# A thirteenth table moved to the one-hot lookup, deeper table and id buffers, and Zlow and h1 laid over the lookup's buffers

A Trainium2 kernel in raw Bass, reviewed for correctness before it was run.

## The reference

~~~python
import numpy as np
import jax
import jax.numpy as jnp
def _softmax(x, axis=-1):
    return jax.nn.softmax(x, axis=axis)
def _gelu(x):
    return jax.nn.gelu(x, approximate=True)
def _silu(x):
    return jax.nn.silu(x)
def _sigmoid(x):
    return jax.nn.sigmoid(x)
def _layernorm(x, axis=-1, eps=1e-05):
    m = jnp.mean(x, axis=axis, keepdims=True)
    v = jnp.var(x, axis=axis, keepdims=True)
    return (x - m) / jnp.sqrt(v + eps)
def _scatter_add(tgt, idx, src, axis=0):
    return tgt.at[idx].add(src)
def _segment_sum(src, seg, n):
    return jax.ops.segment_sum(src, seg, n)
kernel_name = 'mk_dlrm_tower_d1_rec_r8_766735'
def setup_inputs(seed: int=0):
    np.random.seed(seed)
    _w = jnp.asarray
    def _rec_inputs():
        import jax
        import jax.numpy as jnp
        _tk = jax.random.key(seed)
        ids = jnp.stack([jax.random.randint(jax.random.fold_in(_tk, 200 + f), (512,), 0, v, jnp.int32) for f, v in enumerate([12500, 125000, 1250, 12500, 1000, 1000, 1000, 12500, 12500, 1250, 12500, 1250, 1000, 1250, 1250, 1250, 1000, 12500, 1250, 12500, 12500, 1250, 1250, 1000, 1250, 1250])], axis=1)
        tbl_0 = 0.05 * jax.random.normal(jax.random.fold_in(_tk, 500 + 0), (12500, 128), jnp.float32)
        tbl_1 = 0.05 * jax.random.normal(jax.random.fold_in(_tk, 500 + 1), (125000, 128), jnp.float32)
        tbl_2 = 0.05 * jax.random.normal(jax.random.fold_in(_tk, 500 + 2), (1250, 128), jnp.float32)
        tbl_3 = 0.05 * jax.random.normal(jax.random.fold_in(_tk, 500 + 3), (12500, 128), jnp.float32)
        tbl_4 = 0.05 * jax.random.normal(jax.random.fold_in(_tk, 500 + 4), (1000, 128), jnp.float32)
        tbl_5 = 0.05 * jax.random.normal(jax.random.fold_in(_tk, 500 + 5), (1000, 128), jnp.float32)
        tbl_6 = 0.05 * jax.random.normal(jax.random.fold_in(_tk, 500 + 6), (1000, 128), jnp.float32)
        tbl_7 = 0.05 * jax.random.normal(jax.random.fold_in(_tk, 500 + 7), (12500, 128), jnp.float32)
        tbl_8 = 0.05 * jax.random.normal(jax.random.fold_in(_tk, 500 + 8), (12500, 128), jnp.float32)
        tbl_9 = 0.05 * jax.random.normal(jax.random.fold_in(_tk, 500 + 9), (1250, 128), jnp.float32)
        tbl_10 = 0.05 * jax.random.normal(jax.random.fold_in(_tk, 500 + 10), (12500, 128), jnp.float32)
        tbl_11 = 0.05 * jax.random.normal(jax.random.fold_in(_tk, 500 + 11), (1250, 128), jnp.float32)
        tbl_12 = 0.05 * jax.random.normal(jax.random.fold_in(_tk, 500 + 12), (1000, 128), jnp.float32)
        tbl_13 = 0.05 * jax.random.normal(jax.random.fold_in(_tk, 500 + 13), (1250, 128), jnp.float32)
        tbl_14 = 0.05 * jax.random.normal(jax.random.fold_in(_tk, 500 + 14), (1250, 128), jnp.float32)
        tbl_15 = 0.05 * jax.random.normal(jax.random.fold_in(_tk, 500 + 15), (1250, 128), jnp.float32)
        tbl_16 = 0.05 * jax.random.normal(jax.random.fold_in(_tk, 500 + 16), (1000, 128), jnp.float32)
        tbl_17 = 0.05 * jax.random.normal(jax.random.fold_in(_tk, 500 + 17), (12500, 128), jnp.float32)
        tbl_18 = 0.05 * jax.random.normal(jax.random.fold_in(_tk, 500 + 18), (1250, 128), jnp.float32)
        tbl_19 = 0.05 * jax.random.normal(jax.random.fold_in(_tk, 500 + 19), (12500, 128), jnp.float32)
        tbl_20 = 0.05 * jax.random.normal(jax.random.fold_in(_tk, 500 + 20), (12500, 128), jnp.float32)
        tbl_21 = 0.05 * jax.random.normal(jax.random.fold_in(_tk, 500 + 21), (1250, 128), jnp.float32)
        tbl_22 = 0.05 * jax.random.normal(jax.random.fold_in(_tk, 500 + 22), (1250, 128), jnp.float32)
        tbl_23 = 0.05 * jax.random.normal(jax.random.fold_in(_tk, 500 + 23), (1000, 128), jnp.float32)
        tbl_24 = 0.05 * jax.random.normal(jax.random.fold_in(_tk, 500 + 24), (1250, 128), jnp.float32)
        tbl_25 = 0.05 * jax.random.normal(jax.random.fold_in(_tk, 500 + 25), (1250, 128), jnp.float32)
        _rk = jax.random.fold_in(_tk, 7)
        r_dense = -0.000520686 + 1.00062 * jax.random.normal(jax.random.fold_in(_rk, 101), (512, 128), jnp.float32)
        W_top1 = 0.0456912 * jax.random.normal(jax.random.fold_in(_tk, 801), (479, 512), jnp.float32)
        W_top2 = 0.0441942 * jax.random.normal(jax.random.fold_in(_tk, 802), (512, 256), jnp.float32)
        W_top3 = 0.0625 * jax.random.normal(jax.random.fold_in(_tk, 803), (256, 1), jnp.float32)
        b_top1 = jnp.zeros((512,), jnp.float32)
        b_top2 = jnp.zeros((256,), jnp.float32)
        return (r_dense, ids, tbl_0, tbl_1, tbl_2, tbl_3, tbl_4, tbl_5, tbl_6, tbl_7, tbl_8, tbl_9, tbl_10, tbl_11, tbl_12, tbl_13, tbl_14, tbl_15, tbl_16, tbl_17, tbl_18, tbl_19, tbl_20, tbl_21, tbl_22, tbl_23, tbl_24, tbl_25, W_top1, b_top1, W_top2, b_top2, W_top3)
    r_dense, ids, tbl_0, tbl_1, tbl_2, tbl_3, tbl_4, tbl_5, tbl_6, tbl_7, tbl_8, tbl_9, tbl_10, tbl_11, tbl_12, tbl_13, tbl_14, tbl_15, tbl_16, tbl_17, tbl_18, tbl_19, tbl_20, tbl_21, tbl_22, tbl_23, tbl_24, tbl_25, W_top1, b_top1, W_top2, b_top2, W_top3 = _rec_inputs()
    def _L0_rec_setup():
        import jax, jax.numpy as jnp
        import numpy as np
        B, NUM_EMBS, D = (2048, 26, 128)
        key = jax.random.key(seed)
        k1, k2 = jax.random.split(key)
        dense = jax.random.normal(k1, (B, D), dtype=jnp.float32)
        embs = jax.random.normal(k2, (B, NUM_EMBS, D), dtype=jnp.float32)
        return {'dense': dense, 'embs': embs}
    _L0_rec_all = _L0_rec_setup()
    _L0_rec_in = {k: v for k, v in _L0_rec_all.items() if k in ()}
    del _L0_rec_all
    return {'r_dense': r_dense, 'ids': ids, 'tbl_0': tbl_0, 'tbl_1': tbl_1, 'tbl_2': tbl_2, 'tbl_3': tbl_3, 'tbl_4': tbl_4, 'tbl_5': tbl_5, 'tbl_6': tbl_6, 'tbl_7': tbl_7, 'tbl_8': tbl_8, 'tbl_9': tbl_9, 'tbl_10': tbl_10, 'tbl_11': tbl_11, 'tbl_12': tbl_12, 'tbl_13': tbl_13, 'tbl_14': tbl_14, 'tbl_15': tbl_15, 'tbl_16': tbl_16, 'tbl_17': tbl_17, 'tbl_18': tbl_18, 'tbl_19': tbl_19, 'tbl_20': tbl_20, 'tbl_21': tbl_21, 'tbl_22': tbl_22, 'tbl_23': tbl_23, 'tbl_24': tbl_24, 'tbl_25': tbl_25, 'W_top1': W_top1, 'b_top1': b_top1, 'W_top2': W_top2, 'b_top2': b_top2, 'W_top3': W_top3}
def reference(r_dense, ids, tbl_0, tbl_1, tbl_2, tbl_3, tbl_4, tbl_5, tbl_6, tbl_7, tbl_8, tbl_9, tbl_10, tbl_11, tbl_12, tbl_13, tbl_14, tbl_15, tbl_16, tbl_17, tbl_18, tbl_19, tbl_20, tbl_21, tbl_22, tbl_23, tbl_24, tbl_25, W_top1, b_top1, W_top2, b_top2, W_top3):
    import jax
    import jax.numpy as jnp
    def _L0_rec_ref(dense, embs):
        import jax, jax.numpy as jnp
        import numpy as np
        B, NUM_EMBS, D = (2048, 26, 128)
        T = jnp.concatenate([dense[:, None, :], embs], axis=1)
        N = T.shape[1]
        Z = jnp.einsum('bnd,bmd->bnm', T, T)
        iu0, iu1 = jnp.triu_indices(N, k=1)
        return Z[:, iu0, iu1]
    e = jnp.stack([tbl_0[ids[:, 0]], tbl_1[ids[:, 1]], tbl_2[ids[:, 2]], tbl_3[ids[:, 3]], tbl_4[ids[:, 4]], tbl_5[ids[:, 5]], tbl_6[ids[:, 6]], tbl_7[ids[:, 7]], tbl_8[ids[:, 8]], tbl_9[ids[:, 9]], tbl_10[ids[:, 10]], tbl_11[ids[:, 11]], tbl_12[ids[:, 12]], tbl_13[ids[:, 13]], tbl_14[ids[:, 14]], tbl_15[ids[:, 15]], tbl_16[ids[:, 16]], tbl_17[ids[:, 17]], tbl_18[ids[:, 18]], tbl_19[ids[:, 19]], tbl_20[ids[:, 20]], tbl_21[ids[:, 21]], tbl_22[ids[:, 22]], tbl_23[ids[:, 23]], tbl_24[ids[:, 24]], tbl_25[ids[:, 25]]], axis=1)
    z = _L0_rec_ref(r_dense, e)
    z = z.reshape(z.shape[0], -1)
    h = jnp.concatenate([z, r_dense], axis=1)
    h = jnp.maximum(h @ W_top1 + b_top1, 0.0)
    h = jnp.maximum(h @ W_top2 + b_top2, 0.0)
    y = h @ W_top3
    return y
_drawn_inputs = setup_inputs
def setup_inputs(seed=0):
    import zlib
    import numpy as np
    out = dict(_drawn_inputs(seed))
    spreads = {'b_top1': (0.0, 0.1), 'b_top2': (0.0, 0.1)}
    factors = {}
    for name, (base, spread) in spreads.items():
        noise = np.random.default_rng([zlib.crc32(name.encode()), seed]).standard_normal(out[name].shape)
        drawn = base * np.exp(spread * noise) if base else spread * noise
        out[name] = jnp.asarray(drawn.astype(out[name].dtype))
    for name, factor in factors.items():
        out[name] = (out[name] * factor).astype(out[name].dtype)
    return out
~~~

## The kernel before

This version passed the check below.

~~~python
from contextlib import ExitStack
import concourse.bass as bass
from concourse import mybir
P = 128
BATCH = 512
TILES = BATCH // P
D = 128
SIZES = [12500, 125000, 1250, 12500, 1000, 1000, 1000, 12500, 12500, 1250, 12500, 1250, 1000, 1250, 1250, 1250, 1000,
         12500, 1250, 12500, 12500, 1250, 1250, 1000, 1250, 1250]
FIELDS = len(SIZES)
PLACES = FIELDS + 1
PAD = 32
SAMPLES = 4
H1 = 512
H2 = 256
ONEHOT = [4, 5, 6, 12, 16, 23, 2, 9, 11, 13, 14, 15]
K_OH = len(ONEHOT)
OH_ROWS = P
OH_CHUNKS = [-(-SIZES[f] // OH_ROWS) for f in ONEHOT]
KINDS = sorted(set(OH_CHUNKS))
MOST = max(OH_CHUNKS)
TABLES = 3
IDS = 3
HEADED = 2
HEAD = 3
PARTS = 3
HOTS = 8
GROUP = 4
CHUNKS_PER_ROW = 3
CHUNKS_BEHIND = 14
GRAMS_FIRST = {36: 4, 44: 6}
ACT_EVERY = 5
DENSE_AFTER = 5
COPIED_AFTER = 8
ROWS_AFTER = {3: [(0, 0), (0, 1)], 5: [(0, 2), (0, 3)], 7: [(1, 0)], 8: [(1, 1)], 10: [(1, 2)], 11: [(1, 3)]}
GATHERED = [f for f in range(FIELDS) if f not in ONEHOT]
PLACE_FIELDS = ONEHOT + GATHERED
FIRST = 1 + K_OH
ROW_TILES = TILES
LOOKUP_BANKS = 6
GROUPS = [(a, min(4, PLACES - a)) for a in range(FIRST, PLACES, 4)]
CHUNKS = 3
QUADS = P // PAD
LOW = FIELDS - QUADS * CHUNKS
SMALL = LOW - QUADS * CHUNKS
HIGH_ROWS = [LOW + CHUNKS * (g + 1) for g in range(QUADS)]
LOW_ROWS = [LOW - CHUNKS * g for g in range(QUADS)]
LOW_AT = [PAD - n for n in LOW_ROWS]
SMALL_AT = [PAD * (QUADS - SMALL + n) + HIGH_ROWS[QUADS - SMALL + n] for n in range(SMALL)]
MOVES = QUADS + SMALL
SHARED_MOVES = 3
PIECES = H2 // P
BLOCKS = H1 // P
BIAS_AT = PAD + HIGH_ROWS[1]
HALVES = 2
COUPLE = 2
COUPLED = PAD + FIELDS
GRAM_BANKS = 4
BANK = 512
QH = P // SAMPLES // HALVES
ACT_SAMPLES = 2
WARM_UP = 24
LOW_PARTS = {(i, OH_CHUNKS[i] // 2 + 1): (i + 1, 0, OH_CHUNKS[i + 1]) for i in range(1, K_OH - 1)}
LOW_PARTS.update({(0, 0): (0, 0, HEAD), (0, 4): (0, HEAD, OH_CHUNKS[0]), (0, 5): (1, 0, HEAD),
                  (1, 1): (1, HEAD, OH_CHUNKS[1])})
def timeline():
    steps = []
    for i in range(K_OH):
        steps.append(("onehot", 0, i))
        steps += [("rows", t, g) for t, g in ROWS_AFTER.get(i, [])]
    steps += [("gram", 0, 0), ("gram", 0, 1), ("rows", 2, 0), ("gram", 1, 0), ("gram", 1, 1), ("rows", 2, 1),
              ("dense", 0, 0), ("layer1", 0, 0), ("layer1", 0, 1), ("rows", 2, 2), ("layer2", 0, 0), ("rows", 2, 3),
              ("gram", 2, 0), ("gram", 2, 1), ("dense", 1, 0), ("layer1", 1, 0), ("layer1", 1, 1),
              ("rows", 3, 0), ("rows", 3, 1), ("rows", 3, 2), ("dense", 2, 0), ("layer1", 2, 0), ("layer1", 2, 1),
              ("rows", 3, 3), ("gram", 3, 0), ("gram", 3, 1), ("layer2", 1, 0), ("layer2", 2, 0), ("dense", 3, 0),
              ("layer1", 3, 0), ("layer2", 3, 0), ("turn", 0, 0), ("layer3", 3, 0)]
    return steps
STEPS = timeline()
def banks_filled(step):
    return sum(kind == "rows" for kind, _, _ in STEPS[:STEPS.index(step) + 1])
def first_hot(i):
    return sum(OH_CHUNKS[:i])
def ends_group(k):
    return k % GROUP == GROUP - 1 or k + 1 in [first_hot(i + 1) for i in range(K_OH)]
def groups_used(n):
    return sum(ends_group(k) for k in range(n - 1)) + 1
def chunks_first(j):
    return min(j * CHUNKS_PER_ROW - CHUNKS_BEHIND, first_hot(K_OH))
def split_parts(i, c):
    return i + min(i, HEADED) + (1 if i >= HEADED or c < HEAD else 2)
def by_both(t, u):
    return t == TILES - 1 and u % 2 == 1
def units_ready(t, u):
    if by_both(t, u):
        return u // 2 + 1
    return t + 1 + (u // 2 if t == TILES - 1 else 0)
def by_scalar(k):
    return k % ACT_EVERY == ACT_EVERY - 1
def hots_made(k, scalar):
    return sum(by_scalar(x) == scalar for x in range(k + 1))
def dlrm_tower(nc, dense, ids, ids_oh, tbls, small, w1, w2, tail, ends, out):
    f32, f32r, i32 = mybir.dt.float32, mybir.dt.float32r, mybir.dt.int32
    ALU, ACT = mybir.AluOpType, mybir.ActivationFunctionType
    with ExitStack() as ctx:
        def sb(name, shape, dt=f32):
            return ctx.enter_context(nc.sbuf_tensor(name, shape, dt))
        def pb(name, shape):
            return ctx.enter_context(nc.psum_tensor(name, shape, f32))
        def sem(name):
            return ctx.enter_context(nc.semaphore(name))
        idx = sb("idx", [P, TILES, len(GATHERED)], i32)
        dense_t = sb("dense_t", [D, BATCH])
        rows = sb("rows", [P, ROW_TILES, len(GATHERED), D])
        XT = sb("XT", [P, BATCH, PAD])
        Zt = sb("Zt", [P, TILES, CHUNKS, P])
        Zlow = sb("Zlow", [LOW, 2, LOW, P])
        w1_sb = sb("w1_sb", [P, CHUNKS + 1, H1])
        w2_sb = sb("w2_sb", [P, BLOCKS, H2])
        tail_sb = sb("tail_sb", [P, 2, PIECES])
        ident = sb("ident", [P, P])
        h1 = sb("h1", [P, 2, BLOCKS, P])
        h2 = sb("h2", [P, PIECES, P])
        ends_sb = sb("ends_sb", [P, 2, H2])
        h2_sum_sb = sb("h2_sum_sb", [P, H2])
        y_column = sb("y_column", [P, TILES - 1])
        y = sb("y", [1, P])
        y_rows = sb("y_rows", [TILES - 1, P])
        ids_bc = sb("ids_bc", [OH_ROWS, IDS, BATCH], i32)
        rownum_i = sb("rownum_i", [OH_ROWS, len(KINDS), MOST], i32)
        rownum = sb("rownum", [OH_ROWS, len(KINDS), MOST])
        minus_row = sb("minus_row", [OH_ROWS, len(KINDS), MOST])
        table = sb("table", [OH_ROWS, TABLES, MOST * D])
        t_hi = sb("t_hi", [OH_ROWS, PARTS, MOST * D], f32r)
        t_lo = sb("t_lo", [OH_ROWS, PARTS, MOST * D], f32r)
        hot = sb("hot", [OH_ROWS, HOTS, BATCH], f32r)
        apart = sb("apart", [OH_ROWS, 2, BATCH])
        tp = pb("tp", [P, 2, BATCH])
        work = pb("work", [P, LOOKUP_BANKS, BANK])
        gr = work[:, 0:GRAM_BANKS, :].rearrange("p (h k) (q n) -> p h (k q) n", h=HALVES, n=COUPLE * PAD)
        l2 = work[:, GRAM_BANKS, :]
        l1 = work[:, GRAM_BANKS + 1, :].rearrange("p (u b) -> p u b", b=P)
        idx_in, dense_in, w1_in, w2_in = sem("idx_in"), sem("dense_in"), sem("w1_in"), sem("w2_in")
        ids_in = [sem(f"ids_in{i}") for i in range(K_OH)]
        tail_in = [sem(f"tail_in{i}") for i in range(HEADED)]
        table_in = [sem(f"table_in{i}") for i in range(K_OH)]
        rows_in = [[sem(f"rows_in{t}_{g}") for g in range(len(GROUPS))] for t in range(TILES)]
        low_in = [sem(f"low_in{t}") for t in range(TILES)]
        tail_in_last, ends_in = sem("tail_in_last"), sem("ends_in")
        low_in_pool, y_out = sem("low_in_pool"), sem("y_out")
        ident_zero, ident_ready, xt_ready, zt_ready = (
            sem("ident_zero"), sem("ident_ready"), sem("xt_ready"), sem("zt_ready"))
        iota_ready, rownum_ready = sem("iota_ready"), sem("rownum_ready")
        hi_ready, lo_ready, apart_ready = sem("hi_ready"), sem("lo_ready"), sem("apart_ready")
        hot_dve, hot_act, hot_used = sem("hot_dve"), sem("hot_act"), sem("hot_used")
        lookup_copied, last_copied, dense_copied = sem("lookup_copied"), sem("last_copied"), sem("dense_copied")
        tp_full, tp_empty = sem("tp_full"), sem("tp_empty")
        gram_full, gram_dve, gram_act = sem("gram_full"), sem("gram_dve"), sem("gram_act")
        low_dve, low_act = sem("low_dve"), sem("low_act")
        l1_part, l1_full, h1_ready, l2_full = sem("l1_part"), sem("l1_full"), sem("h1_ready"), sem("l2_full")
        h1_act, h2_act = sem("h1_act"), sem("h2_act")
        h2_sum, h2_ready, l3_full, y_ready = sem("h2_sum"), sem("h2_ready"), sem("l3_full"), sem("y_ready")
        turn_full, rows_ready, last_ready = sem("turn_full"), sem("rows_ready"), sem("last_ready")
        def lookup_bank(i):
            return work[:, i % LOOKUP_BANKS, :]
        def l1_block(t, u):
            if t < TILES - 1:
                return l1[:, u, :]
            if u < COUPLE:
                return tp[:, u, 0:P]
            return work[:, u - COUPLE, 0:P]
        def l2_block(t, v):
            if t < TILES - 1:
                return l2[:, 0:H2] if t < TILES - 2 else work[:, GRAM_BANKS + 1, 0:H2]
            return work[:, GRAM_BANKS - 1 - v, 0:P]
        l3 = tp[0:1, 0, P:2 * P]
        y_turned = tp[0:TILES - 1, 1, P:2 * P]
        block = ctx.enter_context(nc.Block())
        def low_stars(queue, t, quadrants, moved):
            queue.wait_ge(low_dve, HALVES * (t + 1))
            queue.wait_ge(low_act, HALVES * (t + 1))
            queue.wait_ge(zt_ready, 1)
            for g in quadrants:
                n = LOW_ROWS[g]
                queue.dma_start(Zt[PAD * g + LOW_AT[g]:PAD * (g + 1), t, :, :].rearrange("n c b -> n (c b)"),
                                Zlow[0:n, t % 2, n - CHUNKS:n, :].rearrange("n c b -> n (c b)")).then_inc(moved, 16)
        @block.sync
        def _(sp):
            def table_ids(i):
                if i >= IDS:
                    sp.wait_ge(hot_used, groups_used(first_hot(i - IDS + 1)))
                sp.dma_start(ids_bc[:, i % IDS, :],
                             ids_oh[i:i + 1, :].broadcast_to((OH_ROWS, BATCH))).then_inc(ids_in[i], 16)
            sp.dma_start(idx[:], ids.rearrange("p (t f) -> p t f", t=TILES)).then_inc(idx_in, 16)
            table_ids(0)
            for i in range(K_OH):
                n = OH_CHUNKS[i]
                if i >= TABLES:
                    sp.wait_ge(lo_ready, split_parts(i - TABLES, MOST))
                for part, (c0, c1) in enumerate([(0, HEAD), (HEAD, n)] if i < HEADED else [(0, n)]):
                    if i == 0 and part == 0:
                        continue
                    sp.dma_start(table[:, i % TABLES, c0 * D:c1 * D],
                                 small[i][:, c0 * D:c1 * D]).then_inc(table_in[i] if part == 0 else tail_in[i], 16)
                if i > 0:
                    table_ids(i)
                if i == DENSE_AFTER:
                    sp.dma_start(dense_t[:], dense).then_inc(dense_in, 16)
            sp.dma_start(w1_sb[:], w1).then_inc(w1_in, 16)
            sp.dma_start(w2_sb[:], w2.rearrange("(j p) k -> p j k", p=P)).then_inc(w2_in, 16)
            sp.dma_start(tail_sb[:], tail).then_inc(tail_in_last, 16)
            sp.dma_start(ends_sb[:], ends.broadcast_to((P, 2 * H2)).rearrange("p (e k) -> p e k", e=2)).then_inc(ends_in, 16)
            for t in range(TILES):
                low_stars(sp, t, range(QUADS - (SHARED_MOVES if t == TILES - 1 else 0)), low_in[t])
                for n, at in enumerate(SMALL_AT):
                    sp.dma_start(Zt[at:at + 1, t, n:SMALL, :],
                                 Zlow[n:n + 1, t % 2, n:SMALL, :]).then_inc(low_in[t], 16)
            sp.wait_ge(rows_ready, 1)
            sp.dma_start(out[0:(TILES - 1) * P, :].rearrange("(t p) o -> t (p o)", t=TILES - 1), y_rows[:]).then_inc(y_out, 16)
            sp.wait_ge(last_ready, 1)
            sp.dma_start(out[(TILES - 1) * P:BATCH, :].rearrange("p o -> o p"), y[:]).then_inc(y_out, 16)
            sp.wait_ge(y_out, 16 * 2)
        @block.gpsimd
        def _(pool):
            nc.gpsimd.memset(ident[:], 0.0).then_inc(ident_zero, 1)
            for v, n in enumerate(KINDS):
                nc.gpsimd.iota(rownum_i[:, v, :], pattern=[[1, MOST]], base=0,
                               channel_multiplier=n).then_inc(iota_ready, 1)
            pool.wait_ge(ident_zero, 1)
            nc.gpsimd.affine_select(out=ident[:], in_=ident[:], compare_op=ALU.not_equal, fill=1.0, base=0,
                                    pattern=[[-1, P]], channel_multiplier=1).then_inc(ident_ready, 1)
            nc.gpsimd.memset(Zt[:], 1.0).then_inc(zt_ready, 1)
            def row_turn(j):
                if 0 < chunks_first(j) and chunks_first(j - 1) < first_hot(K_OH):
                    pool.wait_ge(hot_used, groups_used(chunks_first(j)))
                if j in GRAMS_FIRST:
                    pool.wait_ge(gram_full, GRAMS_FIRST[j])
            pool.wait_ge(idx_in, 16)
            for t in range(TILES):
                for g, (a, n) in enumerate(GROUPS):
                    for place in range(a, a + n):
                        f = PLACE_FIELDS[place - 1]
                        row_turn(t * len(GATHERED) + place - FIRST)
                        nc.gpsimd.indirect_dma_start(
                            rows[:, t, place - FIRST, :], None, tbls[f],
                            bass.IndirectOffsetOnAxis(ap=idx[:, t, place - FIRST:place - FIRST + 1], axis=0)).then_inc(rows_in[t][g], 16)
            low_stars(nc.gpsimd, TILES - 1, range(QUADS - SHARED_MOVES, QUADS), low_in_pool)
        @block.tensor
        def _(pe):
            banks, halves = 0, 0
            def from_dense(t, u):
                nc.tensor.matmul(l1_block(t, u), w1_sb[:, CHUNKS, u * P:(u + 1) * P], dense_t[:, t * P:(t + 1) * P],
                                 start=t == TILES - 1 or u == 0, stop=False)
            def from_pairs(t, u):
                for c in range(CHUNKS):
                    last = nc.tensor.matmul(l1_block(t, u), w1_sb[:, c, u * P:(u + 1) * P],
                                            Zt[:, t, c, :], start=False,
                                            stop=c == CHUNKS - 1 and (t == TILES - 1 or u == BLOCKS - 1))
                return last
            pe.wait_ge(ident_ready, 1)
            for _ in range(WARM_UP):
                nc.tensor.transpose(l1[:, 0, :], ident[:], ident[:])
            for kind, t, i in STEPS:
                tile = slice(t * P, (t + 1) * P)
                bank = banks % 2
                if kind == "rows":
                    if banks >= 2:
                        pe.wait_ge(tp_empty, banks - 1)
                    banks += 1
                if kind == "rows":
                    a, n = GROUPS[i]
                    pe.wait_ge(rows_in[t][i], 16 * n)
                    for j in range(n):
                        last = nc.tensor.transpose(tp[:, bank, j * P:(j + 1) * P],
                                                   rows[:, t, a + j - FIRST, :], ident[:])
                    last.then_inc(tp_full, 1)
                elif kind == "onehot":
                    n = OH_CHUNKS[i]
                    if i >= LOOKUP_BANKS:
                        pe.wait_ge(lookup_copied, i - LOOKUP_BANKS + 1)
                    bank = lookup_bank(i)
                    for c in range(n):
                        k = first_hot(i) + c
                        if c == 0 or (i < HEADED and c == HEAD):
                            pe.wait_ge(hi_ready, split_parts(i, c))
                            pe.wait_ge(lo_ready, split_parts(i, c))
                        pe.wait_ge(hot_act if by_scalar(k) else hot_dve, hots_made(k, by_scalar(k)))
                        nc.tensor.matmul(bank, t_hi[:, i % PARTS, c * D:(c + 1) * D], hot[:, k % HOTS, :],
                                         start=c == 0, stop=False)
                        last = nc.tensor.matmul(bank, t_lo[:, i % PARTS, c * D:(c + 1) * D],
                                                hot[:, k % HOTS, :], start=False, stop=c == n - 1)
                        if ends_group(k):
                            last.then_inc(hot_used, 1)
                elif kind == "gram":
                    pe.wait_ge(tp_empty, banks_filled(("rows", t, len(GROUPS) - 1)))
                    if halves == 0:
                        pe.wait_ge(lookup_copied, K_OH - 1)
                        pe.wait_ge(last_copied, 1)
                        pe.wait_ge(dense_copied, 1)
                        pe.wait_ge(xt_ready, 1)
                    if t == 1 and i == 0:
                        pe.wait_ge(lookup_copied, K_OH)
                    if halves >= HALVES:
                        pe.wait_ge(gram_dve, halves - HALVES + 1)
                        pe.wait_ge(gram_act, halves - HALVES + 1)
                    for q in range(QH):
                        for s in range(0, SAMPLES, COUPLE):
                            b = t * P + (i * SAMPLES + s) * QH + COUPLE * q
                            last = nc.tensor.matmul(gr[PAD * s:PAD * s + COUPLED, halves % HALVES, q, 0:COUPLE * FIELDS],
                                                    XT[:, b:b + COUPLE, :].rearrange("d s n -> d (s n)")[:, 0:COUPLED],
                                                    XT[:, b:b + COUPLE, 1:PLACES], start=True, stop=True)
                    last.then_inc(gram_full, 1)
                    halves += 1
                elif kind == "dense":
                    if t == 0:
                        pe.wait_ge(w1_in, 16)
                        pe.wait_ge(dense_in, 16)
                    elif t < TILES - 1:
                        pe.wait_ge(h1_ready, t)
                    else:
                        pe.wait_ge(gram_dve, HALVES * TILES - 1)
                        pe.wait_ge(gram_act, HALVES * TILES - 1)
                        pe.wait_ge(tp_empty, banks)
                    for u in range(BLOCKS):
                        from_dense(t, u)
                elif kind == "layer1" and t == TILES - 1:
                    pe.wait_ge(gram_dve, HALVES * TILES)
                    pe.wait_ge(gram_act, HALVES * TILES)
                    pe.wait_ge(low_in[t], 16 * (MOVES - SHARED_MOVES))
                    pe.wait_ge(low_in_pool, 16 * SHARED_MOVES)
                    for u in range(BLOCKS):
                        from_pairs(t, u).then_inc(l1_full, 1)
                elif kind == "layer1":
                    if i == 0:
                        pe.wait_ge(gram_dve, HALVES * (t + 1))
                        pe.wait_ge(gram_act, HALVES * (t + 1))
                        pe.wait_ge(low_in[t], 16 * MOVES)
                    for u in range(i * BLOCKS // 2, (i + 1) * BLOCKS // 2):
                        last = from_pairs(t, u)
                    last.then_inc(l1_part, 1)
                elif kind == "layer2" and t < TILES - 1:
                    if t == 0:
                        pe.wait_ge(w2_in, 16)
                    elif t == 1:
                        pe.wait_ge(y_ready, 1)
                    pe.wait_ge(h1_ready, t + 1)
                    for u in range(BLOCKS):
                        last = nc.tensor.matmul(l2_block(t, 0), h1[:, t % 2, u, :], w2_sb[:, u, :], start=u == 0,
                                                stop=u == BLOCKS - 1)
                    last.then_inc(l2_full, 1)
                elif kind == "layer2":
                    for v in range(PIECES):
                        for u in range(BLOCKS):
                            if by_both(t, u):
                                pe.wait_ge(h1_act, units_ready(t, u))
                            else:
                                pe.wait_ge(h1_ready, units_ready(t, u))
                            last = nc.tensor.matmul(l2_block(t, v), w2_sb[:, u, v * P:(v + 1) * P],
                                                    h1[:, t % 2, u, :], start=u == 0, stop=u == BLOCKS - 1)
                        last.then_inc(l2_full, 1)
                elif kind == "layer3":
                    for v in range(PIECES):
                        if v == 0:
                            pe.wait_ge(h2_ready, 1)
                        else:
                            pe.wait_ge(h2_act, 1)
                        last = nc.tensor.matmul(l3, tail_sb[:, 1, v:v + 1], h2[:, v, :], start=v == 0,
                                                stop=v == PIECES - 1)
                    last.then_inc(l3_full, 1)
                elif kind == "turn":
                    pe.wait_ge(y_ready, TILES - 1)
                    nc.tensor.transpose(y_turned, y_column[:], ident[:]).then_inc(turn_full, 1)
        def column(s):
            return s % COUPLE * FIELDS
        def copy_low(copy, t, h, half, s):
            first = h * SAMPLES * QH + s // COUPLE * COUPLE * QH + s % COUPLE
            end = first + COUPLE * QH - 1
            return copy(Zlow[:, t % 2, :, first:end:COUPLE],
                        gr[PAD * s:PAD * s + LOW, half, :, column(s):column(s) + LOW].rearrange("n q m -> n m q"))
        def copy_high(copy, t, h, half, s):
            first = h * SAMPLES * QH + s // COUPLE * COUPLE * QH + s % COUPLE
            end = first + COUPLE * QH - 1
            for g, n in enumerate(HIGH_ROWS):
                last = copy(Zt[PAD * g:PAD * g + n, t, :, first:end:COUPLE],
                            gr[PAD * s:PAD * s + n, half, :, column(s) + n - CHUNKS:column(s) + n].rearrange("n q c -> n c q"))
            return last
        @block.scalar
        def _(act):
            banks, halves = 0, 0
            def high_part(i, c0, c1):
                act.wait_ge(tail_in[i] if i < HEADED and c0 else table_in[i], 16)
                if i >= PARTS:
                    act.wait_ge(hot_used, groups_used(first_hot(i - PARTS + 1)))
                nc.scalar.copy(t_hi[:, i % PARTS, c0 * D:c1 * D],
                               table[:, i % TABLES, c0 * D:c1 * D]).then_inc(hi_ready, 1)
            mine = [k for k in range(first_hot(K_OH)) if by_scalar(k)]
            table_of = [i for i in range(K_OH) for _ in range(OH_CHUNKS[i])]
            def mine_in(i):
                return [k for k in mine if table_of[k] == i]
            def distance(j):
                i = table_of[mine[j]]
                act.wait_ge(ids_in[i], 16)
                act.wait_ge(rownum_ready, 2)
                if j >= 2:
                    act.wait_ge(hot_act, j - 1)
                c = mine[j] - first_hot(i)
                nc.scalar.activation(apart[:, j % 2, :], ids_bc[:, i % IDS, :], ACT.Abs,
                                     bias=minus_row[:, KINDS.index(OH_CHUNKS[i]), c:c + 1]).then_inc(apart_ready, 1)
            def one_hot(k):
                j = mine.index(k)
                act.wait_ge(apart_ready, j + 1)
                if k >= HOTS:
                    act.wait_ge(hot_used, groups_used(k - HOTS + 1))
                nc.scalar.activation(hot[:, k % HOTS, :], apart[:, j % 2, :], ACT.Relu, bias=1.0,
                                     scale=-1.0).then_inc(hot_act, 1)
                if 0 < j < len(mine) - 1:
                    distance(j + 1)
            def copy_lookups(i):
                act.wait_ge(hot_used, groups_used(first_hot(i + 1)))
                if i == K_OH - 1:
                    nc.scalar.copy(XT[:, 0:P, 1 + i], lookup_bank(i)[:, 0:P]).then_inc(last_copied, 1)
                    nc.scalar.copy(XT[:, P:BATCH, 1 + i], lookup_bank(i)[:, P:BATCH]).then_inc(lookup_copied, 1)
                else:
                    nc.scalar.copy(XT[:, :, 1 + i], lookup_bank(i)).then_inc(lookup_copied, 1)
            nc.scalar.dma_start(table[:, 0, 0:HEAD * D], small[0][:, 0:HEAD * D]).then_inc(table_in[0], 16)
            high_part(0, 0, HEAD)
            distance(0)
            high_part(0, HEAD, OH_CHUNKS[0])
            one_hot(mine_in(0)[0])
            high_part(1, 0, HEAD)
            distance(1)
            high_part(1, HEAD, OH_CHUNKS[1])
            for kind, t, i in STEPS:
                if kind == "onehot":
                    for n, k in enumerate(mine_in(i)[1:]):
                        one_hot(k)
                        if n == 0 and i:
                            copy_lookups(i - 1)
                    if i and len(mine_in(i)) < 2:
                        copy_lookups(i - 1)
                    if i + 1 < K_OH:
                        one_hot(mine_in(i + 1)[0])
                    if i + 2 < K_OH:
                        high_part(i + 2, 0, OH_CHUNKS[i + 2])
                    if i == K_OH - 1:
                        copy_lookups(i)
                elif kind == "gram":
                    if halves == 0:
                        act.wait_ge(zt_ready, 1)
                    if i == 0 and t >= 2:
                        act.wait_ge(low_in[t - 2], 16 * MOVES)
                    act.wait_ge(gram_full, halves + 1)
                    first, second = range(SAMPLES - ACT_SAMPLES, SAMPLES)
                    copy_low(nc.scalar.copy, t, i, halves % HALVES, first)
                    copy_low(nc.scalar.copy, t, i, halves % HALVES, second).then_inc(low_act, 1)
                    if t == TILES - 1 and i == 1:
                        copy_high(nc.scalar.copy, t, 0, (halves - 1) % HALVES, second).then_inc(gram_act, 1)
                    copy_high(nc.scalar.copy, t, i, halves % HALVES, first)
                    if t < TILES - 1 or i == 1:
                        copy_high(nc.scalar.copy, t, i, halves % HALVES, second).then_inc(gram_act, 1)
                    halves += 1
                elif kind == "rows":
                    act.wait_ge(tp_full, banks_filled((kind, t, i)))
                    a, n = GROUPS[i]
                    nc.scalar.copy(
                        XT[:, t * P:(t + 1) * P, a:a + n],
                        tp[:, banks % 2, 0:n * P].rearrange("p (n b) -> p b n", n=n)).then_inc(tp_empty, 1)
                    banks += 1
                elif kind == "layer1" and t == TILES - 1:
                    act.wait_ge(l2_full, t - 1)
                    for u in range(1, BLOCKS, 2):
                        act.wait_ge(l1_full, 1 + u)
                        nc.scalar.activation(h1[:, t % 2, u, :], l1_block(t, u), ACT.Relu).then_inc(h1_act, 1)
                elif kind == "layer2" and t == TILES - 1:
                    act.wait_ge(tail_in_last, 16)
                    act.wait_ge(l2_full, t + PIECES)
                    nc.scalar.activation(h2[:, 1, :], l2_block(t, 1), ACT.Relu,
                                         bias=tail_sb[:, 0, 1:2]).then_inc(h2_act, 1)
        @block.vector
        def _(dve):
            halves = 0
            nc.vector.memset(XT[:, :, PLACES:PAD], 0.0).then_inc(xt_ready, 1)
            dve.wait_ge(iota_ready, len(KINDS))
            nc.vector.tensor_copy(rownum[:], rownum_i[:]).then_inc(rownum_ready, 1)
            nc.vector.tensor_scalar(minus_row[:], rownum_i[:], -1.0, None, ALU.mult).then_inc(rownum_ready, 1)
            dve.wait_ge(rownum_ready, 2)
            def low_part(i, c0, c1):
                dve.wait_ge(hi_ready, split_parts(i, c0))
                if i >= PARTS:
                    dve.wait_ge(hot_used, groups_used(first_hot(i - PARTS + 1)))
                nc.vector.tensor_tensor(t_lo[:, i % PARTS, c0 * D:c1 * D], table[:, i % TABLES, c0 * D:c1 * D],
                                        t_hi[:, i % PARTS, c0 * D:c1 * D].bitcast(f32),
                                        ALU.subtract).then_inc(lo_ready, 1)
            def end_tile(t):
                if t == 0:
                    dve.wait_ge(ends_in, 16)
                else:
                    dve.wait_ge(y_ready, t)
                dve.wait_ge(l2_full, t + 1)
                nc.vector.tensor_tensor(h2_sum_sb[:], l2_block(t, 0), ends_sb[:, 0, :], ALU.add).then_inc(h2_sum, 1)
                dve.wait_ge(h2_sum, t + 1)
                nc.vector.scalar_tensor_tensor(out=h2_sum_sb[:], in0=h2_sum_sb[:], scalar=0.0, in1=ends_sb[:, 1, :],
                                               op0=ALU.max, op1=ALU.mult,
                                               accum_out=y_column[:, t:t + 1]).then_inc(y_ready, 1)
            low_part(*LOW_PARTS[0, 0])
            for kind, t, i in STEPS:
                if kind == "onehot":
                    dve.wait_ge(ids_in[i], 16)
                    for c in range(OH_CHUNKS[i]):
                        if (i, c) in LOW_PARTS and i + c:
                            low_part(*LOW_PARTS[i, c])
                        k = first_hot(i) + c
                        if not by_scalar(k):
                            if k >= HOTS:
                                dve.wait_ge(hot_used, groups_used(k - HOTS + 1))
                            v = KINDS.index(OH_CHUNKS[i])
                            nc.vector.tensor_scalar(hot[:, k % HOTS, :], ids_bc[:, i % IDS, :],
                                                    rownum[:, v, c:c + 1], None,
                                                    ALU.is_equal).then_inc(hot_dve, 1)
                    if i == COPIED_AFTER:
                        dve.wait_ge(dense_in, 16)
                        nc.vector.tensor_copy(XT[:, :, 0], dense_t[:]).then_inc(dense_copied, 1)
                elif kind == "gram":
                    if halves == 0:
                        dve.wait_ge(zt_ready, 1)
                    if i == 0 and t >= 2:
                        dve.wait_ge(low_in[t - 2], 16 * MOVES)
                    dve.wait_ge(gram_full, halves + 1)
                    first, second = range(SAMPLES - ACT_SAMPLES)
                    copy_low(nc.vector.tensor_copy, t, i, halves % HALVES, first)
                    copy_low(nc.vector.tensor_copy, t, i, halves % HALVES, second).then_inc(low_dve, 1)
                    if t == TILES - 1 and i == 1:
                        copy_high(nc.vector.tensor_copy, t, 0, (halves - 1) % HALVES, second).then_inc(gram_dve, 1)
                    copy_high(nc.vector.tensor_copy, t, i, halves % HALVES, first)
                    if t < TILES - 1 or i == 1:
                        copy_high(nc.vector.tensor_copy, t, i, halves % HALVES, second).then_inc(gram_dve, 1)
                    halves += 1
                elif kind == "layer1" and i == (1 if t < TILES - 1 else 0):
                    if t >= 2:
                        dve.wait_ge(l2_full, t - 1)
                    if t < TILES - 1:
                        dve.wait_ge(l1_part, 2 * (t + 1))
                        nc.vector.tensor_scalar(h1[:, t % 2, :, :], l1[:], 0.0, None, ALU.max).then_inc(h1_ready, 1)
                    else:
                        for u in range(0, BLOCKS, 2):
                            dve.wait_ge(l1_full, 1 + u)
                            nc.vector.tensor_scalar(h1[:, t % 2, u, :], l1_block(t, u), 0.0, None,
                                                    ALU.max).then_inc(h1_ready, 1)
                            if u == 0:
                                end_tile(TILES - 2)
                elif kind == "layer2" and t < TILES - 2:
                    end_tile(t)
                elif kind == "layer2" and t == TILES - 1:
                    dve.wait_ge(tail_in_last, 16)
                    dve.wait_ge(l2_full, t + 1)
                    nc.vector.tensor_scalar(h2[:, 0, :], l2_block(t, 0), tail_sb[:, 0, 0:1], 0.0,
                                            ALU.add, ALU.max).then_inc(h2_ready, 1)
                elif kind == "layer3":
                    dve.wait_ge(l3_full, 1)
                    nc.vector.tensor_copy(y[:], l3).then_inc(last_ready, 1)
                elif kind == "turn":
                    dve.wait_ge(turn_full, 1)
                    nc.vector.tensor_copy(y_rows[:], y_turned).then_inc(rows_ready, 1)
def kernel(**inputs):
    import numpy as np
    import concourse.bacc as bacc
    from concourse import mybir as mb
    from concourse.bass_utils import run_bass_kernel_spmd as run
    nc = bacc.Bacc("TRN2", target_bir_lowering=False, num_devices=1)
    place_of = {0: 0, **{f + 1: 1 + i for i, f in enumerate(PLACE_FIELDS)}}
    top1 = np.asarray(inputs["W_top1"])
    w1 = np.zeros((P, CHUNKS + 1, H1), top1.dtype)
    pairs = [sorted((place_of[n], place_of[m])) for n in range(PLACES) for m in range(n + 1, PLACES)]
    for row, (n, m) in enumerate(pairs):
        if m > LOW:
            g, c = divmod(m - LOW - 1, CHUNKS)
            w1[PAD * g + n, c] = top1[row]
        elif m > SMALL:
            g, c = divmod(m - SMALL - 1, CHUNKS)
            g = QUADS - 1 - g
            w1[PAD * g + LOW_AT[g] + n, c] = top1[row]
        else:
            w1[SMALL_AT[n], m - 1] = top1[row]
    w1[BIAS_AT, CHUNKS - 1] = np.asarray(inputs["b_top1"])
    w1[:, CHUNKS] = top1[len(pairs):]
    ids = np.asarray(inputs["ids"])
    arrays = {"dense": np.asarray(inputs["r_dense"]).T, "ids": ids[:, GATHERED].reshape(TILES, P, -1).transpose(1, 0, 2).reshape(P, -1), "ids_oh": ids[:, ONEHOT].T, "w1": w1, "w2": inputs["W_top2"],
              "tail": np.stack([np.asarray(inputs["b_top2"]).reshape(PIECES, P).T,
                                np.asarray(inputs["W_top3"]).reshape(PIECES, P).T], axis=1),
              "ends": np.concatenate([np.asarray(inputs["b_top2"]).reshape(1, H2),
                                      np.asarray(inputs["W_top3"]).reshape(1, H2)], axis=1)}
    arrays.update({f"tbl_{f}": inputs[f"tbl_{f}"] for f in GATHERED})
    for i, f in enumerate(ONEHOT):
        padded = np.zeros((OH_ROWS * OH_CHUNKS[i], D), np.asarray(inputs[f"tbl_{f}"]).dtype)
        padded[:SIZES[f]] = np.asarray(inputs[f"tbl_{f}"])
        arrays[f"small_{i}"] = padded.reshape(OH_ROWS, OH_CHUNKS[i] * D)
    arrays = {n: np.ascontiguousarray(a) for n, a in arrays.items()}
    aps = {n: nc.dram_tensor(n, a.shape, mb.dt.from_np(a.dtype), kind="ExternalInput").ap() for n, a in arrays.items()}
    out = nc.dram_tensor("y_out_dram", (BATCH, 1), mb.dt.float32, kind="ExternalOutput").ap()
    dlrm_tower(nc, aps["dense"], aps["ids"], aps["ids_oh"], {f: aps[f"tbl_{f}"] for f in GATHERED},
               [aps[f"small_{i}"] for i in range(K_OH)], aps["w1"], aps["w2"], aps["tail"], aps["ends"], out)
    r = run(nc, [arrays], core_ids=[0])
    return r.results[0]["y_out_dram"]
~~~

## The change

Field 18 (1250 rows) leaves the indirect gathers and joins the one-hot matmul lookup. This makes 13 one-hot tables of 118 chunks and 13 gathered fields per tile. Table and id loads get five slots instead of three so that the sync queue can run further ahead. SBUF room comes from placing `Zlow` over `table` and `h1` over `apart`, since the lookup has finished with both by the time the tower needs them. The gather pacing in `GRAMS_FIRST` is reset for 52 gathers.

~~~diff
--- before.py
+++ after.py
@@ -12,24 +12,24 @@
 PAD = 32
 SAMPLES = 4
 H1 = 512
 H2 = 256
-ONEHOT = [4, 5, 6, 12, 16, 23, 2, 9, 11, 13, 14, 15]
+ONEHOT = [4, 5, 6, 12, 16, 23, 2, 9, 11, 13, 14, 15, 18]
 K_OH = len(ONEHOT)
 OH_ROWS = P
 OH_CHUNKS = [-(-SIZES[f] // OH_ROWS) for f in ONEHOT]
 KINDS = sorted(set(OH_CHUNKS))
 MOST = max(OH_CHUNKS)
-TABLES = 3
-IDS = 3
+TABLES = 5
+IDS = 5
 HEADED = 2
 HEAD = 3
 PARTS = 3
 HOTS = 8
 GROUP = 4
 CHUNKS_PER_ROW = 3
 CHUNKS_BEHIND = 14
-GRAMS_FIRST = {36: 4, 44: 6}
+GRAMS_FIRST = {37: 4, 41: 6}
 ACT_EVERY = 5
 DENSE_AFTER = 5
 COPIED_AFTER = 8
 ROWS_AFTER = {3: [(0, 0), (0, 1)], 5: [(0, 2), (0, 3)], 7: [(1, 0)], 8: [(1, 1)], 10: [(1, 2)], 11: [(1, 3)]}
@@ -112,14 +112,12 @@
         dense_t = sb("dense_t", [D, BATCH])
         rows = sb("rows", [P, ROW_TILES, len(GATHERED), D])
         XT = sb("XT", [P, BATCH, PAD])
         Zt = sb("Zt", [P, TILES, CHUNKS, P])
-        Zlow = sb("Zlow", [LOW, 2, LOW, P])
         w1_sb = sb("w1_sb", [P, CHUNKS + 1, H1])
         w2_sb = sb("w2_sb", [P, BLOCKS, H2])
         tail_sb = sb("tail_sb", [P, 2, PIECES])
         ident = sb("ident", [P, P])
-        h1 = sb("h1", [P, 2, BLOCKS, P])
         h2 = sb("h2", [P, PIECES, P])
         ends_sb = sb("ends_sb", [P, 2, H2])
         h2_sum_sb = sb("h2_sum_sb", [P, H2])
         y_column = sb("y_column", [P, TILES - 1])
@@ -133,8 +131,10 @@
         t_hi = sb("t_hi", [OH_ROWS, PARTS, MOST * D], f32r)
         t_lo = sb("t_lo", [OH_ROWS, PARTS, MOST * D], f32r)
         hot = sb("hot", [OH_ROWS, HOTS, BATCH], f32r)
         apart = sb("apart", [OH_ROWS, 2, BATCH])
+        Zlow = table.rearrange("p t w -> p (t w)")[0:LOW, 0:2 * LOW * P].rearrange("p (t n b) -> p t n b", t=2, n=LOW)
+        h1 = apart.rearrange("p t (u b) -> p t u b", b=P)
         tp = pb("tp", [P, 2, BATCH])
         work = pb("work", [P, LOOKUP_BANKS, BANK])
         gr = work[:, 0:GRAM_BANKS, :].rearrange("p (h k) (q n) -> p h (k q) n", h=HALVES, n=COUPLE * PAD)
         l2 = work[:, GRAM_BANKS, :]
~~~

## The check

The check is the build for the chip, then a run in the instruction-level simulator with its race detector on. The run must end, and the outputs must be finite and agree with the reference within bounds. The ways it can end:

A. it passes
B. a data race: two accesses to the same memory (SBUF, PSUM or DRAM) that nothing orders, a PSUM bank conflict among them
C. a semaphore race: a wait that different increments can meet, or an increment or clear that is not ordered with a wait and can change what the wait sees
D. deadlock or hang: instructions wait on each other for ever, whether the build finds the cycle, the simulator stops, or the run times out
E. NaN or inf turns up in an output or on the way
F. wrong values: finite, but they differ from the reference by more than the check allows
G. a read of memory that was never written or still holds another tile's data, or an access out of bounds
H. the build refuses the kernel: no space, an operand or instruction that the hardware rules do not allow, or a check of the builder such as low-precision accumulation
I. the chip stops the program with an error

## The review, before the run

**Space.** `Zlow` (14336 B) and the old `h1` (4096 B) go. `table` grows to 25600 B, `ids_bc` to 10240 B, and `rows` shrinks to 26624 B. The total is about 205.8 kB per partition, against about 211.9 kB before, so it fits. The views keep shape and dtype: `Zlow` needs 2·14·128 = 3584 of 6400 elements, and `apart` is exactly 2·4·128. `rearrange` is called directly on a tensor handle here, a small build risk.

**Zlow over table.** It covers slots 0, 1 and most of 2, last used by tables 10, 11 and 12.
- The last reads are `high_part(12)` (`hi_ready` 15) and `low_part(12)` (`lo_ready` 15).
- PE waits for both at 15 before lookup 12 and only later raises `gram_full`. Both `copy_low` users wait on `gram_full`.
- The table DMAs are ordered through `table_in`, then `hi_ready`. Safe.

**h1 over apart.** The last read of `apart` raises `hot_act`. PE waits for it before its matmul, and DVE waits on the much later `l1_part`. Safe.

**Five slots.** Table i waits `lo_ready` at `split_parts(i - TABLES, MOST)`: 2, 4, 5 and so on, matching the order of `LOW_PARTS`. Id slots wait for `hot_used` of table i−5. Safe.

**Gathers.** The groups are now (14,4), (18,4), (22,4), (26,1).
- Row 37 waits for `gram_full` 4, which needs rows up to j=29.
- Row 41 waits for 6, which needs rows up to j=38.
- The `hot_used` pacing stays behind `ROWS_AFTER`: after table 11, 108 chunks are done and j=25 asks for 61.
- No cycle found.

**ScalarE chunks.** k % 5 == 4 gives 23 chunks, at least one per table. The `distance`/`one_hot` chain covers all of them.

**PSUM lookup banks.** This is the place that deserves the least trust. `lookup_bank(i)` is `work[:, i % LOOKUP_BANKS, :]` with six banks.
- With 12 tables the last lookup was i=11, in bank 5. The Gram matmuls use only banks 0 to 3.
- With 13 tables the last is i=12, and 12 % 6 = 0. Reuse by lookup 12 itself is guarded, since PE waits `lookup_copied` ≥ 7, so lookup 6 has left bank 0.

The exit from bank 0 is not guarded. ScalarE empties lookup 12 in two copies:
- columns 0:128, which raises `last_copied`;
- columns 128:512, which raises `lookup_copied` from 12 to 13.

Before the first Gram half, PE waits only for `pe.wait_ge(lookup_copied, K_OH - 1)`, which is 12, and `pe.wait_ge(last_copied, 1)`. The wait for `lookup_copied` ≥ `K_OH` stands only at `if t == 1 and i == 0`.

That split allowed an overlap which was harmless while the last lookup sat in bank 5. Now `gr` half 0 is banks 0 and 1, with q = 0..7 filling bank 0 in steps of 64 columns. From q = 2 on, gram(0,0) writes columns 128 and up on partitions 0..57 and 64..121. ScalarE's second copy reads columns 128:512 of that bank on all partitions.

Nothing else orders the two. `tp_empty` ≥ 4 belongs to rows (0,3), copied long before, while `dense_copied` and `xt_ready` come from DVE. PE is released just as ScalarE starts the second copy, so they also overlap in time. Even the q = 0 and 1 writes share the bank and quadrants with that read; the Trainium skill's PSUM page says two engines on one bank and quadrant collide and that the chip does not arbitrate. The overwritten columns would also corrupt place 13 for tiles 1 to 3, but the race detector should report first.

**Numerics.** The hi/lo split, zero padding to 1280 rows, `place_of` and the `w1` packing follow `PLACE_FIELDS`, so the new order is consistent.

Chances: A 4%, B 87%, C 1%, D 2%, E 0.5%, F 2%, G 1%, H 2%, I 0.5%.

Forecast: B.

## The result

The version failed with a data race.

~~~text
PsumBankConflict: PSUM bank conflict (core 0): PE WRITE(work) and the earlier Activation READ(work) both use PSUM bank 2, partitions 0-31, and nothing orders them: the earlier instruction is Activation instruction #84 and engine PE is only synchronized with Activation instructions through #83. Two engines may not access one 2048-byte PSUM bank within the same 32-partition quadrant at the same time, reads included and whether or not their bytes overlap (here partitions 0-127 on Activation and 0-57 on PE): the bank is one single-ported RAM per partition and the hardware does not arbitrate. On trn2 the NEFF runs to completion and NRT reports TRAINIUM_NC_ERROR_TYPE_PSUM_COLLISION (NRT_EXEC_COMPLETED_WITH_ERR, code 1004), a colliding read can return corrupted data and a colliding Activation or DVE write is mostly dropped; measured for every pairing of a PE write, an Activation read or write and a DVE read or write in one block, clean across quadrants and across banks. Order the two with a semaphore wait, or put them on different banks. (neuron-cc's scheduler fences such pairs, in a pass concourse does not run; Tile serializes the accesses to each PSUM bank.)
Prior Instruction I-1501 : ACT TensorCopy out=[dt.float32@XT_set+4109:[[16384, 128], [32, 384]]] in=[dt.float32@work_set+128:[[3072, 128], [1, 384]]]  update:S[lookup_copied]++1
Current Instruction I-817 :  PE Matmult wait:S[xt_ready]>=1 out=[dt.float32@work_set:[[3072, 58], [1, 52]]] in=[dt.float32@XT_set+1:[[16384, 128], [32, 2], [1, 26]], dt.float32@XT_set:[[16384, 128], [1, 58]]] start_tensor_calc=True stop_tensor_calc=True tile_size=(128, 64) tile_position=(0, 0) 
~~~

## The repair

A later version passed the same check. Against the failing version:

~~~diff
--- before.py
+++ after.py
@@ -161,7 +161,7 @@
         h2_sum, h2_ready, l3_full, y_ready = sem("h2_sum"), sem("h2_ready"), sem("l3_full"), sem("y_ready")
         turn_full, rows_ready, last_ready = sem("turn_full"), sem("rows_ready"), sem("last_ready")
         def lookup_bank(i):
-            return work[:, i % LOOKUP_BANKS, :]
+            return work[:, (i - K_OH) % LOOKUP_BANKS, :]
         def l1_block(t, u):
             if t < TILES - 1:
                 return l1[:, u, :]
~~~

## Why

**The fault.** The change appends field 18 to `ONEHOT`, so `K_OH` goes from 12 to 13. The line that places each lookup in PSUM was left as it was: `return work[:, i % LOOKUP_BANKS, :]`, with `LOOKUP_BANKS = 6`.

With 12 tables the last lookup was i = 11, in work bank 5. With 13 it is i = 12, and 12 % 6 = 0. Work bank 0 is also the first Gram bank, because `gr` is built on `work[:, 0:GRAM_BANKS, :]` and half 0 is banks 0 and 1.

The last lookup leaves its bank in two ScalarE copies:

- Columns 0 to 127 raise `last_copied` to 1.
- Columns 128 to 511 raise `lookup_copied` from 12 to 13.

Before the first Gram half PE waits for `pe.wait_ge(lookup_copied, K_OH - 1)`, which is 12, and for `last_copied`. The wait for `K_OH` stands only at `if t == 1 and i == 0`. So PE may start gram(0,0) while the second copy is still reading. The other waits there are `tp_empty`, already met by earlier copies, and `dense_copied` and `xt_ready`, which come from VectorE. None of them orders that copy.

**The message fits.**

- The prior instruction reads `work_set+128`, 384 elements, and writes `XT_set+4109`. Since 4109 = 128·32 + 13, this is place 13 (i = 12) from batch column 128 on: the second copy.
- The current instruction is a Gram matmul writing `work_set` from column 0, 52 columns by 58 partitions, which is q = 0, s = 0 of half 0.
- `tp` takes two banks before `work`, so the tool's bank 2 agrees with work bank 0.
- PE is synchronized "through #83" and the read is #84. That fits a wait that covers the first copy and stops short of the second.

The bytes of this pair do not overlap: columns 0 to 51 against 128 to 511. The report rests on the shared bank and quadrant. At q = 2 to 7 the Gram half would write columns 128 and up of that bank, so there is a byte overlap later in the same half.

**The repair.** `(i - K_OH) % LOOKUP_BANKS` counts banks back from the end. For i = 12 it gives −1 % 6 = 5, so the last lookup is again outside the Gram banks. Lookups 7 to 10 take banks 0 to 3, and lookup 11 takes bank 4. All of these are copied out by `lookup_copied` 12, which PE does wait for.

Bank 5 is next written by the dense step of tile 0. That comes after gram(1,0), where PE has waited for `lookup_copied` 13. Reuse inside the lookup keeps its distance of six, so the guard `lookup_copied, i - LOOKUP_BANKS + 1` still fits.

This cures the race and does not merely silence the check: the two engines no longer share a bank there, and the split copy keeps its overlap. With `K_OH` = 12 the new formula equals the old one.

`TABLES`, `IDS`, `GRAMS_FIRST`, `Zlow` over `table` and `h1` over `apart` have nothing to do with the failure. The passing version keeps them all.

Waiting for `lookup_copied` ≥ `K_OH` before the first Gram half would also order the pair, at the price of the overlap (not run).

**Not settled.** The report shows missing order. It does not show how wrong the outputs would have been.

## On a chip

Yes, it could do harm: if the ScalarE read and the PE write meet, the tool message says the run completes with code 1004 and the read can return corrupted data, and the Trainium skill's PSUM page reports the same as measured on trn2. The code adds a plain overwrite as well, since Gram steps q = 2 to 7 write columns of that bank that the second copy may not have read yet. How often the two would meet on a chip is not shown.

## The review in hindsight

The review named the right letter and the right pair of instructions. The deciding step was to put the new count into the unchanged modulus, "12 % 6 = 0", and then to ask which semaphore covers each of the two exit copies instead of taking the wait on `K_OH - 1` as complete.

It also noted that "Even the q = 0 and 1 writes share the bank and quadrants with that read", which is the kind of pair the tool reported, with no bytes in common.

One claim is about timing: "so they also overlap in time". It is plausible, because the copies and the memset behind the other waits stand earlier in the ScalarE and VectorE queues, which leaves `last_copied` as the wait that releases PE. The report does not show when each access ran; it shows that nothing orders the two, and that was enough for the detector.

Its findings of safety for the overlaid `Zlow` and `h1`, the five slots and the gather pacing are consistent with the later version, which keeps those lines and passes.

## What to carry to other kernels

When a list that drives a rotation through banks grows by one, recompute where the last item lands, because code after the loop may depend on that place without naming it. When a buffer is emptied in several copies with separate semaphores, check that every later writer of the bank is ordered after every one of them. For two engines in PSUM, compare bank and quadrant and not bytes: the conflict reported here had disjoint columns. If the last place is what matters, counting the index back from the end, as the repair does, holds it fixed; the other places then move with the count and need the same check.
